# A change to a kernel

A Trainium2 kernel in raw Bass. Each change is traced through the code before it is run; then its result is given, and at the end why.

## The inputs

From the reference program:

~~~python
kernel_name = 'mk_conv_seq_d1_conv_nchw256_r4_8e952e'
~~~

The reference program's inputs, by name, type and shape:

~~~text
x: float32 [32, 64, 16, 16]
L0_conv_dw0_w: float32 [64, 1, 3, 3]
L0_conv_dw0_s: float32 [64]
L0_conv_dw0_b: float32 [64]
L0_conv_f0_w1: float32 [128, 64, 1, 1]
L0_conv_f0_s1: float32 [128]
L0_conv_f0_b1: float32 [128]
L0_conv_f0_w2: float32 [64, 128, 1, 1]
L0_conv_f0_s2: float32 [64]
L0_conv_f0_b2: float32 [64]
L0_conv_wq: float32 [64, 64]
L0_conv_wkv: float32 [128, 64]
L0_conv_pos: float32 [1, 49, 64]
L0_conv_scale_p: float32 [1, 1, 64]
L0_conv_dwc_w: float32 [16, 1, 5, 5]
L0_conv_dwc_b: float32 [16]
L0_conv_proj_w: float32 [64, 64]
L0_conv_proj_b: float32 [64]
L0_conv_dw1_w: float32 [64, 1, 3, 3]
L0_conv_dw1_s: float32 [64]
L0_conv_dw1_b: float32 [64]
L0_conv_f1_w1: float32 [128, 64, 1, 1]
L0_conv_f1_s1: float32 [128]
L0_conv_f1_b1: float32 [128]
L0_conv_f1_w2: float32 [64, 128, 1, 1]
L0_conv_f1_s2: float32 [64]
L0_conv_f1_b2: float32 [64]
~~~

## The kernel

This version passes the check below. Parts that the changes do not touch are left out, as marked.

~~~python
from contextlib import ExitStack
import numpy as np
# ... lines 3 to 9 stand in the diff
B, C, HW, HID = 32, 64, 16, 128
NH, HD, WR = 4, 16, 7
PX = HW * HW
NG = 8
GP = 2
GC = GP * PX
TOK = WR * HW
NT = 5
NS = 2 * NT
TC = 2 * C
GAP = PX + HW
RING = 3
# ... lines 22 to 31 stand in the diff
    for name, n in table:
        out[name] = (at, at + n)
        at += n
    return out, at
CCOL, CTOT = columns(CONSTS)
FCOL, FTOT = columns(FIRST)
WCOL, WTOT = columns(WEIGHTS)
def shape_constants():
    c = np.zeros((128, CTOT), np.float32)
    def put(name):
        a, b = CCOL[name]
        return c[:, a:b]
    put("ident")[:] = np.eye(128)
    tok = np.arange(128)
    band_ok = tok < TOK
    wx = np.minimum(tok % HW // WR, 2)
    n_band = tok // HW * WR + tok % HW - WR * wx
    pair, low = tok // 64, tok % 64
    bot_ok = low >= 32
    n_bot = (low // HW - 2) * WR + tok % HW - WR * wx
    same = wx[:, None] == wx[None]
    put("mask_band")[:] = same & band_ok[:, None] & band_ok[None]
    put("mask_bot")[:] = same & bot_ok[:, None] & bot_ok[None] & (pair[:, None] == pair[None])
    put("head_mask")[:] = (tok[:, None] % C // HD) == np.arange(NH)[None]
    put("win_band")[:] = (wx[:, None] == np.arange(3)[None]) & band_ok[:, None]
    for j in range(2):
# ... lines 58 to 69 stand in the diff
    for y_out in range(WR):
        for x_out in range(HW):
            for dy in range(5):
# ... lines 73 to 77 left out
class Count:
    def __init__(self, sem):
        self.sem, self.n = sem, 0
    def mark(self, ins):
        ins.then_inc(self.sem, 1)
        self.n += 1
        return self.n
def window_block_kernel(nc, x, first, weights, consts, matrix, x3_out, out):
    x_v = x.rearrange("(g i) (e c) h w -> g c (i e) (h w)", i=2 * GP, e=2)
    out_v = out.rearrange("(g j a) c h w -> g (a c) j (h w)", j=GP, a=2)
    with ExitStack() as ctx:
        def sb(name, *shape, dt=F32):
            return ctx.enter_context(nc.sbuf_tensor(name, list(shape), dt))
        def sem(name):
            return ctx.enter_context(nc.semaphore(name))
        ps = ctx.enter_context(nc.psum_tensor("ps", [128, 8 * 512], F32))
        def bank(k, n=1):
            return ps[:, 512 * k:512 * (k + n)]
        P_DW, P_H, P_QK, P_V = 0, 1, 3, 6
        cst = sb("cst", 128, CTOT)
        wts = sb("wts", 128, WTOT)
        fst = sb("fst", 128, FTOT)
        def cc(name, p=128):
            a, b = CCOL[name]
            return cst[0:p, a:b]
        def ww(name, p=128):
            a, b = WCOL[name]
            return wts[0:p, a:b]
        def ff(name, p=128):
            a, b = FCOL[name]
            return fst[0:p, a:b]
# ... lines 109 to 118 left out
        wqk = sb("wqk_bd", 128, 4, C)
        projc = sb("projc", 128, 1)
        sp = sb("sp", 128, 8, C)
        inv = sb("inv", 128, C)
        etile = sb("etile", 128, C)
# ... lines 124 to 132 stand in the diff
        t3 = sb("t3", 128, 2, NS, TC)
        s6 = sb("s6", 128, NS, TC)
        half2 = sb("half2", 128, 2 * NS, C // 2)
        nrm = sb("nrm", 128, 4, 20)
        foc = sb("foc", 128, 2, 20)
        kf = sb("kf", 128, NS, C)
# ... lines 139 to 145 left out
        qt = sb("qt", 128, GP, PX)
        y = sb("y", 128, NG, GC)
        tband = sb("tband", TOK, HD, TOK)
# ... lines 149 to 155 stand in the diff
        h_ps, h_ready, f_ps, res_ready = sem("h_ps"), sem("h_ready"), sem("f_ps"), sem("res_ready")
        qk_ps, v_ps, tq_ready, kraw_ready, tk_ready = sem("qk_ps"), sem("v_ps"), sem("tq_ready"), sem("kraw_ready"), sem("tk_ready")
        half2_ready, half6_ready = sem("half2_ready"), sem("half6_ready")
        sq_ready, t3_ready, s6_ready = sem("sq_ready"), sem("t3_ready"), sem("s6_ready")
        ratio_ready, foc_ready, kf_ready = sem("ratio_ready"), sem("foc_ready"), sem("kf_ready")
        v_ready, vm_ready = sem("v_ready"), sem("vm_ready")
        kv_ps, kv_ready, ks_ps, prod_ready, q2_ready = sem("kv_ps"), sem("kv_ready"), sem("ks_ps"), sem("prod_ready"), sem("q2_ready")
        qt_ps, qt_ready, y_ps, y_ready = sem("qt_ps"), sem("qt_ready"), sem("y_ps"), sem("y_ready")
# ... lines 164 to 194 stand in the diff
        def taps_of(m, tile, dx):
            v = xr[:, m % RING, :, 0:PX]
            v = v.rearrange("p (j t) n -> p t j n", j=GP) if m < NG else v.rearrange("p (t j) n -> p t j n", j=GP)
            v = v[:, tile].rearrange("p j (h w) -> p j h w", w=HW)
            return v[:, :, :, max(dx, 0):HW + min(dx, 0)]
        @block.sync
# ... lines 201 to 210 stand in the diff
                eng.dma_start(at[64:96, :, 0:PX - HW], x_v[m][:, :, HW:PX]).then_inc(xr_in[m % RING], 16)
            def spread(m):
                g = m - NG
                eng.wait_ge(x3_ready, g + 1)
                eng.wait_ge(dw_ps, m - RING + 1)
                eng.dma_start(x3_out[g], x3[:, g % 2, :, :].rearrange("p j n -> p (j n)")).then_inc(x3_stored, 16)
                eng.wait_ge(x3_stored, 16 * (g + 1))
                at = xr[:, m % RING, :, :].rearrange("p (t j) n -> p t (j n)", j=GP)
                n = GP * GAP
                src = x3_out[g].rearrange("(t c) n -> c t n", c=32)
                eng.dma_start(at[32:64], src).then_inc(xr_in[m % RING], 16)
                eng.dma_start(at[0:32, :, HW:n], src[:, :, 0:n - HW]).then_inc(xr_in[m % RING], 16)
                eng.dma_start(at[64:96, :, 0:n - HW], src[:, :, HW:n]).then_inc(xr_in[m % RING], 16)
# ... lines 224 to 238 stand in the diff
        def _(eng):
            eng.memset(x3[:, :, :, PX:GAP], 0.0).then_inc(zeroed, 1)
            eng.memset(wqk[:, :, :], 0.0).then_inc(zeroed, 1)
            eng.wait_ge(c_in, 16)
            def cubes(g):
# ... lines 244 to 247 left out
                eng.tensor_tensor(t3[:, g % 2, :, :], sq[:, :, :], tqk[:, g % 2, :, :], ALU.mult).then_inc(t3_ready, 1)
            def halves2(g):
# ... lines 250 to 253 left out
                eng.tensor_tensor(half2[:, :, :], halves[:, :, 0:C // 2], halves[:, :, C // 2:C], ALU.add).then_inc(half2_ready, 1)
# ... lines 255 to 258 left out
            def mask_band(g):
# ... lines 260 to 262 left out
                for w in range(3):
                    last = eng.tensor_scalar(vmb[:, w, :, :], vband[:, g, :, :], cc("win_band")[:, w:w + 1], 0.0,
                                             ALU.mult, ALU.add)
                last.then_inc(vm_ready, 1)
            def mask_bot(g):
                eng.wait_ge(v_ready, 2 * (g + 1))
                if g >= 1:
                    eng.wait_ge(kv_ps, g)
                for w in range(6):
                    last = eng.tensor_scalar(vmt[:, w, :, :], vbot[:, g, :, :], cc("win_bot")[:, w:w + 1], 0.0,
                                             ALU.mult, ALU.add)
                last.then_inc(vm_ready, 1)
            for g in range(NG):
                cubes(g)
                halves2(g)
                halves6(g)
                mask_bot(g)
# ... lines 280 to 286 stand in the diff
                if m >= 2:
                    eng.wait_ge(res_ready, m - 1)
                eng.activation(x1[:, m % 2, :], dw_bank(m), ACT.Identity, bias=ff(f"dw{s}b")).then_inc(x1_ready, 1)
            def hidden(m):
                s = m // NG
                for a in range(2):
                    eng.wait_ge(h_ps, 2 * m + a + 1)
                    if m >= 2 and a == 0:
                        eng.wait_ge(f_ps, m - 1)
                    eng.activation(hid[:, m % 2, a, :], bank(P_H + a), ACT.Relu,
                                   bias=ff(f"f{s}b1")).then_inc(h_ready, 1)
            def take_v(g):
                eng.wait_ge(v_ps, g + 1)
                src = ps[:, 512 * P_V:512 * P_V + 1024].rearrange("p (a n) -> p a n", a=2)
                eng.activation(vband[:, g, :, :].rearrange("p (t a) c -> p a t c", a=2),
                               src[:, :, 0:4 * C].rearrange("p a (t c) -> p a t c", c=C), ACT.Copy).then_inc(v_ready, 1)
                eng.activation(vbot[:, g, :, :], src[:, :, 4 * C:5 * C], ACT.Copy).then_inc(v_ready, 1)
            def squares(g):
                eng.wait_ge(tq_ready, g + 1)
                eng.wait_ge(tk_ready, g + 1)
                if g >= 1:
                    eng.wait_ge(ratio_ready, g)
                eng.activation(sq[:, :, :], tqk[:, g % 2, :, :], ACT.Square).then_inc(sq_ready, 1)
            def sixth(g):
                eng.wait_ge(t3_ready, g + 1)
                if g >= 1:
                    eng.wait_ge(ratio_ready, g)
                eng.activation(s6[:, :, :], t3[:, g % 2, :, :], ACT.Square).then_inc(s6_ready, 1)
            def ratio(g):
                eng.wait_ge(ratio_ready, g + 1)
                eng.activation(foc[:, g % 2, :], nrm[:, 3, :], ACT.Sqrt).then_inc(foc_ready, 1)
            def take_qt(g):
                eng.wait_ge(qt_ps, g + 1)
                eng.activation(qt[:, :, :], bank(P_V).rearrange("p (j n) -> p j n", j=GP), ACT.Copy).then_inc(qt_ready, 1)
            def take_kv(g):
                eng.wait_ge(kv_ps, g + 1)
                if g >= 1:
                    eng.wait_ge(y_ps, g)
                src = ps[:, 512 * P_QK:512 * P_QK + 1536].rearrange("p (k n) -> p k n", k=3)[:, :, 0:384]
                for h in range(NH):
                    last = eng.activation(kv[:, :, :].rearrange("p (k s) c -> p k (s c)", k=3)[:, :, h:384:NH],
                                          src[:, :, h:384:NH], ACT.Copy, scale=cc("head_mask")[:, h:h + 1])
                last.then_inc(kv_ready, 1)
            def take_y(g):
                eng.wait_ge(y_ps, g + 1)
                eng.activation(y[:, g, :], bank(P_V + 1), ACT.Copy).then_inc(y_ready, 1)
            def take_fm(c):
                eng.wait_ge(fm_ps, c + 1)
                half, part = chunk(c)
                if part < 4:
                    src = bank(FM_BANK[c])[0:TOK].rearrange("p (d s h) -> p s d h", d=4, h=NH)
                    dst = fmband[:, 32 * half:32 * half + 32, 16 * part:16 * part + 16]
                else:
# ... lines 340 to 392 stand in the diff
                        last = eng.matmul(dst[:, :, max(-dx, 0):HW - max(dx, 0)], dwst[:, s, tile % 2, dx + 1, :],
                                          taps_of(m, tile, dx), start=(dx == 0), stop=(dx == 1))
                last.then_inc(dw_ps, 1)
            def ffn1(m):
                s = m // NG
# ... lines 398 to 409 stand in the diff
            def ffn2(m):
                s = m // NG
                for a in range(2):
                    eng.wait_ge(h_ready, 2 * m + a + 1)
                    last = eng.matmul(dw_bank(m)[64 * a:64 * a + 64], w2t[:, s, :], hid[:, m % 2, a, :], start=True, stop=True)
                last.then_inc(f_ps, 1)
# ... lines 416 to 422 stand in the diff
                for t in range(4):
                    at = PX * (t % 2) + TOK * (t // 2)
                    for a in range(2):
                        p = slice(64 * a, 64 * a + 64)
                        o = 512 * (P_QK + a) + TC * t
                        eng.matmul(ps[:, o:o + TC], x2[p, g, at:at + 128], wqk[p, 2 * a:2 * a + 2, :],
                                   start=True, stop=True)
                for j in range(GP):
                    at, o = PX * j + PX - 64, 512 * (P_QK + 2)
                    last = eng.matmul(ps[64 * j:64 * j + 64, o:o + 2 * TC], x2[:, g, at:at + 64],
# ... lines 433 to 442 stand in the diff
                    at = PX * (t % 2) + TOK * (t // 2)
                    for a in range(2):
                        p = slice(64 * a, 64 * a + 64)
                        o = 512 * (P_V + a) + C * t
                        eng.matmul(ps[:, o:o + C], x2[p, g, at:at + 128], ww("wv")[p], start=True, stop=True)
                for j in range(GP):
                    at = PX * j + PX - 64
                    for a in range(2):
                        p = slice(64 * a, 64 * a + 64)
                        o = 512 * (P_V + a) + 4 * C
                        last = eng.matmul(ps[64 * j:64 * j + 64, o:o + C], x2[p, g, at:at + 64], ww("wv")[p],
                                          start=True, stop=True)
                last.then_inc(v_ps, 1)
# ... lines 456 to 461 stand in the diff
                for t in range(4):
                    b, j = divmod(t, 2)
# ... lines 464 to 467 left out
                for a in range(2):
                    o = 512 * (P_QK + 2)
                    last = eng.matmul(ps[64 * a:64 * a + 64, o:o + 384], kf[:, 8 + a, :],
                                      vmt[:, :, a, :], start=True, stop=True)
# ... lines 472 to 490 stand in the diff
                v = bank(P_V).rearrange("p (j n) -> p j n", j=GP)
                eng.transpose(v[:, :, PX - 64:PX], q2[:, 8:10, :].rearrange("p s c -> p (s c)"), ident)
                for t in range(4):
                    b, j = divmod(t, 2)
                    last = eng.transpose(v[:, j, TOK * b:TOK * b + TOK], q2[0:TOK, 2 * t:2 * t + 2, :].rearrange("p s c -> p (s c)"), cc("ident", TOK)[:, 0:TOK])
                last.then_inc(qt_ps, 1)
            def attend(g):
                eng.wait_ge(kv_ready, g + 1)
                eng.wait_ge(qt_ready, g + 1)
                for j in range(GP):
                    for wy in range(3):
                        for wx in range(3):
                            slot = (6 * j + 3 * wy + wx if wy < 2 else 12 + 3 * j + wx)
                            ry, rx = slice(WR * wy, min(WR * wy + WR, HW)), slice(WR * wx, min(WR * wx + WR, HW))
                            for a in range(2):
# ... lines 506 to 509 left out
                                last = eng.matmul(dst, kv[p, slot, :], src, start=True, stop=True)
                last.then_inc(y_ps, 1)
            def window_conv(c):
# ... lines 513 to 516 left out
                if same:
                    eng.wait_ge(fm_ready, same[-1] + 1)
                eng.wait_ge(v_ready, 8 * (half + 1))
                gs = slice(4 * half, 4 * half + 4)
                out_ps = bank(FM_BANK[c])
                if part < 4:
                    for d in range(4):
                        dc = 4 * part + d
                        last = eng.matmul(out_ps[0:TOK, 128 * d:128 * d + 128], tband[:, dc, :],
                                          vband[0:TOK, gs, :, NH * dc:NH * dc + NH].rearrange("p g s h -> p (g s) h"),
                                          start=True, stop=True)
                else:
                    for dc in range(HD):
                        for p in (slice(32, 64), slice(96, 128)):
                            last = eng.matmul(out_ps[p, 32 * dc:32 * dc + 32], tbot[p, dc, :],
                                              vbot[p, gs, :, NH * dc:NH * dc + NH].rearrange("p g s h -> p (g s) h"),
# ... lines 533 to 540 stand in the diff
                eng.transpose(v[:, :, PX - 64:PX], fmbot[:, 2 * g:2 * g + 2, :].rearrange("p s c -> p (s c)"), ident)
                for t in range(4):
                    b, j = divmod(t, 2)
                    s = 8 * g + 2 * t
                    last = eng.transpose(v[:, j, TOK * b:TOK * b + TOK],
                                         fmband[:, s:s + 2, :].rearrange("p s c -> p (s c)"), cc("ident", TOK)[:, 0:TOK])
                last.then_inc(tp_ps, 1)
            def project(g):
                eng.wait_ge(ysum_ready, g + 1)
                if g >= 1:
# ... lines 551 to 599 stand in the diff
            def link(ins):
                eng.wait_ge(dve_step, step.mark(ins))
            def spread_taps(s):
                link(eng.tensor_tensor(dwr[:, s, :, :], ff(f"dw{s}w", 96).rearrange("p (e x) -> p e x", e=2),
# ... lines 604 to 609 left out
            def residual(m):
                s, g = divmod(m, NG)
                eng.wait_ge(f_ps, m + 1)
                eng.wait_ge(x1_ready, m + 1)
                dst = x2[:, g, :] if s == 0 else y[:, g, :]
                eng.scalar_tensor_tensor(dst, dw_bank(m), ff(f"f{s}b2"), x1[:, m % 2, :], ALU.add, ALU.add)\
                   .then_inc(res_ready, 1)
            def qk_src():
                return ps[:, 512 * P_QK:512 * P_QK + NS * TC].rearrange("p (s n) -> p s n", s=NS)
            def q_t(g):
                eng.wait_ge(qk_ps, g + 1)
                if g >= 2:
                    eng.wait_ge(t3_ready, g - 1)
                eng.scalar_tensor_tensor(tqk[:, g % 2, :, 0:C], qk_src()[:, :, 0:C], 0.0,
                                         etile[:, :].unsqueeze(1).broadcast_to([128, NS, C]), ALU.max, ALU.add)\
                   .then_inc(tq_ready, 1)
            def k_raw(g):
                eng.wait_ge(qk_ps, g + 1)
                if g >= 1:
                    eng.wait_ge(tk_ready, g)
                eng.tensor_tensor(kraw[:, :, :], qk_src()[:, :, C:TC], pose[:, :, :], ALU.add).then_inc(kraw_ready, 1)
            def k_t(g):
                eng.wait_ge(kraw_ready, g + 1)
                if g >= 2:
                    eng.wait_ge(t3_ready, g - 1)
                    eng.wait_ge(sq_ready, g - 1)
                eng.scalar_tensor_tensor(tqk[:, g % 2, :, C:TC], kraw[:, :, :], 0.0,
                                         etile[:, :].unsqueeze(1).broadcast_to([128, NS, C]), ALU.max, ALU.add)\
                   .then_inc(tk_ready, 1)
            def norm2(g):
                eng.wait_ge(half2_ready, g + 1)
                step.mark(eng.tensor_reduce(nrm[:, 0, :], half2[:, :, :], AX_X, ALU.add))
            def norm6(g):
                eng.wait_ge(half6_ready, g + 1)
                link(eng.tensor_reduce(nrm[:, 1, :], s6[:, :, :].rearrange("p s (k c) -> p (s k) c", c=C)[:, :, 0:C // 2], AX_X, ALU.add))
                link(eng.reciprocal(nrm[:, 2, :], nrm[:, 1, :]))
                eng.tensor_tensor(nrm[:, 3, :], nrm[:, 0, :], nrm[:, 2, :], ALU.mult).then_inc(ratio_ready, 1)
            def ratio_of(g, qk, n):
                f = foc[:, g % 2, :].rearrange("p (s k) -> p s k", k=2)[:, :, qk]
                return f.unsqueeze(2).broadcast_to([128, NS, n])
            def k_focus(g):
# ... lines 651 to 657 stand in the diff
                eng.tensor_tensor(q2[:, :, :], ps[:, o:o + NS * C].rearrange("p (s c) -> p s c", s=NS),
                                  t3[:, g % 2, :, 0:C], ALU.mult).then_inc(prod_ready, 1)
            def q_scale(g):
# ... lines 661 to 670 left out
            def q_final(g):
# ... lines 672 to 679 left out
                eng.tensor_tensor(q2[:, 8:10, :].rearrange("p s (h c) -> p s h c", c=HD),
                                  t3[:, g % 2, 8:10, 0:C].rearrange("p s (h c) -> p s h c", c=HD),
                                  r[:, 32:40, :].rearrange("p (s h) c -> p s h c", h=NH), ALU.mult).then_inc(q2_ready, 1)
            def add_fm(g):
                eng.wait_ge(tp_ps, g + 1)
                eng.wait_ge(y_ready, g + 1)
                eng.tensor_tensor(y[:, g, :], y[:, g, :], turn_bank(g), ALU.add).then_inc(ysum_ready, 1)
            def attended(g):
                m = NG + g
# ... lines 689 to 696 stand in the diff
            eng.memset(xr[0:32, :, :, 0:HW], 0.0).then_inc(xr_zero, 1)
            eng.memset(xr[64:96, :, :, PX - HW:PX], 0.0).then_inc(xr_zero, 1)
            def scale_ffn(s):
                eng.tensor_tensor(w1t[:, s, :], ww(f"w1_{s}"), ww(f"f{s}s1"), ALU.mult)
# ... lines 701 to 710 stand in the diff
            link(eng.tensor_scalar(sp[:, 5, :], sp[:, 2, :], 1.0, None, ALU.subtract))
            link(eng.tensor_scalar(sp[:, 6, :], sp[:, 5, :], 0.0, None, ALU.is_equal))
# ... lines 713 to 735 stand in the diff
            link(eng.tensor_tensor(kpad[:, 3, :], kpad[:, 2, :], kpad[:, 2, :], ALU.mult))
            link(eng.tensor_reduce(kpn[:, 0:1], kpad[:, 3, :], AX_X, ALU.add))
            link(eng.tensor_tensor(kpad[:, 4, :], kpad[:, 2, :], kpad[:, 3, :], ALU.mult))
            link(eng.tensor_tensor(kpad[:, 3, :], kpad[:, 4, :], kpad[:, 4, :], ALU.mult))
# ... lines 740 to 792 stand in the diff
    f = {k.replace("L0_conv_", ""): np.ascontiguousarray(v) for k, v in inputs.items()}
    dt = f["x"].dtype
    consts, tokens = shape_constants()
    order = np.arange(C).reshape(NH, HD).T.ravel()
    w, first = np.zeros((128, WTOT), dt), np.zeros((128, FTOT), dt)
    def put(name, value, times=1):
        a, b = WCOL[name] if name in WCOL else FCOL[name]
        value = value.reshape(value.shape[0], -1)
        for k in range(times):
            n = value.shape[0]
            (w if name in WCOL else first)[n * k:n * k + n, a:a + value.shape[1]] = value
# ... lines 804 to 822 left out
    proj = np.zeros((2, C, 2, C), dt)
# ... lines 824 to 834 left out
~~~

## The check

Each version is built for the chip and then run in the instruction-level simulator with its race detector on. The run must end, and the outputs must be finite and agree with the reference within bounds. A version can fail by a data race, a semaphore race, a deadlock, NaN or inf, wrong values, a read of memory that it has not written, or a refusal by the build. The simulator fills memory that was never written with NaN and refuses most reads of bytes that still belong to an earlier tile.

## Change 1, to the kernel above

~~~diff
--- before.py
+++ after.py
@@ -3,7 +3,6 @@
 import concourse.bass as bass
 from concourse import mybir
 F32 = mybir.dt.float32
-BF16 = mybir.dt.bfloat16
 ALU = mybir.AluOpType
 ACT = mybir.ActivationFunctionType
 AX_X = mybir.AxisListType.X
@@ -22,10 +21,10 @@
 TILES = 4
 EPS = 1e-6
 CONSTS = [("ident", 128), ("mask_band", 128), ("mask_bot", 128), ("head_mask", NH),
-          ("win_band", 3), ("win_bot", 6), ("pad_sum", 96), ("pad_of", 256)]
+          ("win_band", 3), ("win_bot", 6), ("pad_sum", 128)]
 FIRST = [("eye3", 32), ("dw0w", 6), ("dw0s", 2), ("dw0b", 1), ("dw1w", 6), ("dw1s", 2), ("dw1b", 1),
-         ("f0b1", 1), ("f0b2", 1), ("f1b1", 1), ("f1b2", 1), ("dwcb", 1), ("projb", 1)]
-WEIGHTS = [("w1_0", 128), ("f0s1", 128), ("w2_0", C), ("f0s2", C), ("scale", C), ("wqk", 128), ("wv", C),
+         ("f0b1", 1), ("f0b2", 1), ("f1b1", 1), ("f1b2", 1), ("dwcb", 1), ("projb", 1), ("scale", C)]
+WEIGHTS = [("w1_0", 128), ("f0s1", 128), ("w2_0", C), ("f0s2", C), ("wqk", 128), ("wv", C),
            ("postok", 2 * C), ("pos", C), ("proj", 128), ("w1_1", 128), ("f1s1", 128), ("w2_1", C), ("f1s2", C)]
 def columns(table):
     at, out = 0, {}
@@ -58,12 +57,11 @@
         put("win_bot")[:, 3 * j:3 * j + 3] = (wx[:, None] == np.arange(3)[None]) & (bot_ok & (pair == j))[:, None]
     n = np.arange(WR * WR)
     right, below = n % WR >= 2, n // WR >= 2
-    for part in (0, 32, 64):
-        for kind, padding in enumerate([right, below, right | below]):
-            put("pad_sum")[0:WR * WR, part + kind] = padding
-        put("pad_of")[part, 0:128] = band_ok & (wx == 2)
-        put("pad_of")[part + 1, 128:256] = bot_ok & (wx < 2)
-        put("pad_of")[part + 2, 128:256] = bot_ok & (wx == 2)
+    for row, padding in ((TOK, right), (0, below), (1, right | below)):
+        put("pad_sum")[0:WR * WR, row] = padding
+    put("mask_band")[TOK] = band_ok & (wx == 2)
+    put("mask_bot")[0] = bot_ok & (wx < 2)
+    put("mask_bot")[1] = bot_ok & (wx == 2)
     return c, [np.where(ok, n_of, 0) for n_of, ok in ((n_band, band_ok), (n_bot, bot_ok))]
 def window_matrix(w):
     t = np.zeros((TOK, HD, TOK), w.dtype)
@@ -124,9 +122,6 @@
         pose = sb("pose", 128, NS, C)
         kpad = sb("kpad", 49, 6, C)
         kpn = sb("kpn", 49, 4)
-        padr = sb("padr", 96, C)
-        padrhs = sb("padrhs", 96, 8, C, dt=BF16)
-        pad_of = sb("pad_of", 96, 2, 128, dt=BF16)
         tqk = sb("tqk", 128, 2, NS, TC)
         kraw = sb("kraw", 128, NS, C)
         sq = sb("sq", 128, NS, TC)
@@ -149,7 +144,7 @@
         tbot = sb("tbot", 128, HD, 32)
         fmband = sb("fmband", TOK, NG * 8, C)
         fmbot = sb("fmbot", 128, NG * 2, C)
-        f_in, w_in, c_in, t_in = sem("f_in"), sem("w_in"), sem("c_in"), sem("t_in")
+        f_in, w1_in, w2_in, c_in, t_in = sem("f_in"), sem("w1_in"), sem("w2_in"), sem("c_in"), sem("t_in")
         xr_in = [sem(f"xr_in{k}") for k in range(RING)]
         zeroed, xr_zero = sem("zeroed"), sem("xr_zero")
         x3_ready, dw_ps, x1_ready = sem("x3_ready"), sem("dw_ps"), sem("x1_ready")
@@ -164,31 +159,29 @@
         fm_ps, fm_ready = sem("fm_ps"), sem("fm_ready")
         tp_ps, ysum_ready, pj_ps = sem("tp_ps"), sem("ysum_ready"), sem("pj_ps")
         stored = sem("stored")
-        exp_ready, ln_ready, pad_root = sem("exp_ready"), sem("ln_ready"), sem("pad_root")
+        exp_ready, ln_ready, pad_root, warmed = sem("exp_ready"), sem("ln_ready"), sem("pad_root"), sem("warmed")
         projc_ps, pads_ps, projc_read = sem("projc_ps"), sem("pads_ps"), sem("projc_read")
         abs_ready, u_ready, taps_ready, ffn_ready = sem("abs_ready"), sem("u_ready"), sem("taps_ready"), sem("ffn_ready")
-        qk_ready, pad_ratio, pads_focused, set_up = sem("qk_ready"), sem("pad_ratio"), sem("pads_focused"), sem("set_up")
+        qk_ready, pad_ratio, pads_focused = sem("qk_ready"), sem("pad_ratio"), sem("pads_focused")
         x3_stored = sem("x3_stored")
         dve_step, pads_taken = sem("dve_step"), sem("pads_taken")
         FM_SLOTS = {4: [0, 1, 2, 3, 4], 8: [5, 6, 7, 8, 9]}
         FM_BANK = [1, 2, 1, 2, 1, 1, 2, 1, 2, 1]
         FM_PARTS = [2, 0, 1, 3, 4, 0, 2, 3, 1, 4]
-        SLOTS = 2 * NG
-        LATE = NG + 2
-        LEAD = 3
-        DW_BANK = [0] * LATE + [7, 0, 5, 6, 7, 0]
+        LAST = NG + 1
+        AHEAD = 2
+        FM_FIRST = 5
+        DW_BANK = [0, 7] + [0] * 10 + [5, 6, 7, 0]
         def chunk(c):
             return c // 5, FM_PARTS[c]
         def chunks_before(n):
             return sum(len(chunks) for slot, chunks in FM_SLOTS.items() if slot < n)
         def dw_bank(m):
             return bank(DW_BANK[m])
-        def bank_before(m):
-            return max((k for k in range(m) if DW_BANK[k] == DW_BANK[m]), default=-1)
         def turn_bank(g):
-            return bank(1 if g < 5 else 3)
+            return bank(1 if g < NG - 1 else 3)
         def project_bank(g):
-            return bank(2 if g < 5 else 4)
+            return bank(2 if g < NG - 1 else 4)
         def loads(m):
             return 48 * len(range(m % RING, m + 1, RING))
         block = ctx.enter_context(nc.Block())
@@ -201,10 +194,8 @@
         def _(eng):
             eng.dma_start(fst[:, :], first).then_inc(f_in, 16)
             def load(m):
-                if m == 0:
-                    eng.wait_ge(xr_zero, 2)
-                if m >= 1:
-                    eng.wait_ge(dw_ps, max(m - RING + 1, 1))
+                if m >= RING:
+                    eng.wait_ge(dw_ps, m - RING + 1)
                 at = xr[:, m % RING, :, :]
                 eng.dma_start(at[32:64, :, 0:PX], x_v[m]).then_inc(xr_in[m % RING], 16)
                 eng.dma_start(at[0:32, :, HW:PX], x_v[m][:, :, 0:PX - HW]).then_inc(xr_in[m % RING], 16)
@@ -224,15 +215,23 @@
             def store(g):
                 eng.wait_ge(res_ready, NG + g + 1)
                 eng.dma_start(out_v[g], y[:, g, :].rearrange("p (j n) -> p j n", j=GP)).then_inc(stored, 16)
+            half = WCOL["f0s2"][1]
             load(0)
-            eng.dma_start(wts[:, :], weights).then_inc(w_in, 16)
-            for m in range(1, NG):
+            eng.dma_start(wts[:, 0:half], weights[:, 0:half]).then_inc(w1_in, 16)
+            load(1)
+            eng.dma_start(wts[:, half:WTOT], weights[:, half:WTOT]).then_inc(w2_in, 16)
+            for m in range(2, NG):
                 load(m)
-            for g in range(NG):
+            spread(NG)
+            for g in range(1, 5):
                 spread(NG + g)
-                if g >= LEAD:
-                    store(g - LEAD)
-            for g in range(NG - LEAD, NG):
+                if g < 4:
+                    store(g - 1)
+            spread(NG + 5)
+            spread(NG + 6)
+            store(3)
+            spread(NG + 7)
+            for g in range(4, NG):
                 store(g)
             eng.wait_ge(stored, 16 * NG)
         @block.gpsimd
@@ -280,7 +279,6 @@
                 mask_band(g)
         @block.scalar
         def _(eng):
-            eng.dma_start(cst[:, :], consts).then_inc(c_in, 16)
             def widened(m):
                 s = m // NG
                 eng.wait_ge(dw_ps, m + 1)
@@ -340,53 +338,71 @@
                     src = bank(FM_BANK[c]).rearrange("p (d s h) -> p s d h", d=HD, h=NH)
                     dst = fmbot[:, 8 * half:8 * half + 8, :]
                 eng.activation(dst.rearrange("p s (d h) -> p s d h", h=NH), src, ACT.Copy).then_inc(fm_ready, 1)
-            eng.wait_ge(c_in, 16)
+            eng.wait_ge(f_in, 16)
             eng.wait_ge(abs_ready, 1)
             eng.activation(sp[:, 1, :], sp[:, 0, :], ACT.Exp, scale=-1.0).then_inc(exp_ready, 1)
             eng.wait_ge(u_ready, 1)
             eng.activation(sp[:, 3, :], sp[:, 2, :], ACT.Ln).then_inc(ln_ready, 1)
+            eng.wait_ge(w1_in, 16)
+            eng.dma_start(cst[:, :], consts).then_inc(c_in, 16)
             widened(0)
             hidden(0)
-            eng.wait_ge(dw_ps, 1)
+            widened(1)
+            hidden(1)
+            squares(0)
+            widened(2)
+            take_v(0)
+            hidden(2)
+            eng.wait_ge(pad_ratio, 1)
+            eng.activation(kpn[:, 2:3], kpn[:, 3:4], ACT.Sqrt).then_inc(pad_root, 1)
+            sixth(0)
+            widened(3)
+            hidden(3)
+            ratio(0)
             eng.dma_start(tband[:, :, :], matrix).then_inc(t_in, 16)
             eng.dma_start(tbot[32:64, :, :], matrix[0:32, :, 0:32]).then_inc(t_in, 16)
             eng.dma_start(tbot[96:128, :, :], matrix[0:32, :, 0:32]).then_inc(t_in, 16)
-            eng.wait_ge(pad_ratio, 1)
-            eng.activation(kpn[:, 2:3], kpn[:, 3:4], ACT.Sqrt).then_inc(pad_root, 1)
-            for n in range(1, LATE):
+            eng.wait_ge(c_in, 16)
+            for n in range(2, LAST):
                 g1, g2 = n - 1, n - 2
-                if g1 < NG:
-                    squares(g1)
-                widened(n)
-                if g1 < NG:
-                    take_v(g1)
-                if 0 <= g2:
-                    take_kv(g2)
-                hidden(n)
-                if 0 <= g2:
-                    take_qt(g2)
-                if g1 < NG:
-                    sixth(g1)
+                squares(g1)
+                widened(n + AHEAD)
+                take_v(g1)
+                take_kv(g2)
+                hidden(n + AHEAD)
+                take_qt(g2)
+                sixth(g1)
                 for k in FM_SLOTS.get(n, []):
                     take_fm(k)
-                if g1 < NG:
-                    ratio(g1)
-                if 0 <= g2:
-                    take_y(g2)
-            widened(LATE)
-            for n in range(LATE, SLOTS):
-                if n + 1 < SLOTS:
-                    widened(n + 1)
-                hidden(n)
+                ratio(g1)
+                take_y(g2)
+            widened(LAST + AHEAD)
+            take_kv(NG - 1)
+            take_qt(NG - 1)
+            hidden(LAST + AHEAD)
+            take_y(NG - 1)
+            for m in range(LAST + AHEAD + 1, 2 * NG):
+                widened(m)
+                hidden(m)
         @block.tensor
         def _(eng):
             def conv(m):
                 s = m // NG
                 eng.wait_ge(xr_in[m % RING], loads(m))
-                if DW_BANK[m] == 7 and bank_before(m) < 0:
+                if m == 0:
+                    eng.wait_ge(xr_zero, 2)
+                elif m == 2:
+                    eng.wait_ge(res_ready, 1)
+                elif 2 < m < 12:
+                    eng.wait_ge(res_ready, m)
+                elif m == 12:
+                    eng.wait_ge(kv_ready, NG)
+                elif m == 13:
+                    eng.wait_ge(qt_ready, NG)
+                elif m == 14:
                     eng.wait_ge(y_ready, NG)
-                elif bank_before(m) >= 0:
-                    eng.wait_ge(res_ready, bank_before(m) + 1)
+                elif m == 15:
+                    eng.wait_ge(res_ready, 12)
                 for dx in (0, -1, 1):
                     for tile in range(TILES):
                         dst = dw_bank(m)[32 * tile:32 * tile + 32].rearrange("p (r w) -> p r w", w=HW)
@@ -398,12 +414,15 @@
                 eng.wait_ge(x1_ready, m + 1)
                 if m >= 1:
                     eng.wait_ge(h_ready, 2 * m)
-                if m == 2:
-                    eng.wait_ge(pads_taken, 1)
-                if m > min(FM_SLOTS):
-                    eng.wait_ge(fm_ready, chunks_before(m))
-                if 0 <= m + LEAD - NG < 5:
-                    eng.wait_ge(x3_ready, m + LEAD - NG + 1)
+                n = m - AHEAD
+                if n > min(FM_SLOTS):
+                    eng.wait_ge(fm_ready, chunks_before(n))
+                if FM_FIRST <= n < LAST:
+                    eng.wait_ge(x3_ready, n - FM_FIRST + 1)
+                elif n == LAST:
+                    eng.wait_ge(x3_ready, 6)
+                elif n == LAST + 1:
+                    eng.wait_ge(x3_ready, 7)
                 for a in range(2):
                     p = slice(64 * a, 64 * a + 64)
                     eng.matmul(bank(P_H + a), w1t[p, s, :], x1[p, m % 2, :], start=True, stop=True).then_inc(h_ps, 1)
@@ -416,7 +435,6 @@
             def project_qk(g):
                 if g == 0:
                     eng.wait_ge(qk_ready, 1)
-                    eng.wait_ge(projc_read, 1)
                 eng.wait_ge(res_ready, g + 1)
                 if g >= 2:
                     eng.wait_ge(kv_ready, g - 1)
@@ -433,10 +451,12 @@
                                       wqk[:, :, :].rearrange("p s c -> p (s c)"), start=True, stop=True)
                 last.then_inc(qk_ps, 1)
             def pad_sums():
+                eng.wait_ge(c_in, 16)
                 eng.wait_ge(pads_focused, 1)
-                eng.wait_ge(h_ready, 4)
-                eng.matmul(bank(P_H)[0:96, 0:64], cc("pad_sum", 49), kpad[:, 5, :], start=True, stop=True).then_inc(pads_ps, 1)
+                eng.matmul(bank(5)[:, 448:512], cc("pad_sum", 49), kpad[:, 5, :], start=True, stop=True).then_inc(pads_ps, 1)
             def project_v(g):
+                if g == 0:
+                    eng.wait_ge(res_ready, 2)
                 if g >= 1:
                     eng.wait_ge(prod_ready, g)
                 for t in range(4):
@@ -456,6 +476,8 @@
             def key_value(g):
                 eng.wait_ge(kf_ready, g + 1)
                 eng.wait_ge(vm_ready, 2 * (g + 1))
+                if g == 0:
+                    eng.wait_ge(projc_read, 1)
                 if g + 1 < NG:
                     eng.wait_ge(kraw_ready, g + 2)
                     eng.wait_ge(tq_ready, g + 2)
@@ -472,19 +494,14 @@
                 last.then_inc(kv_ps, 1)
             def key_sum(g):
                 eng.wait_ge(kf_ready, g + 1)
-                if g == 0:
-                    eng.wait_ge(set_up, 1)
                 eng.wait_ge(v_ready, 2 * (g + 1))
                 if g >= 1:
                     eng.wait_ge(qt_ready, g)
                     eng.wait_ge(y_ready, g)
                 o = 512 * P_V
-                eng.matmul(ps[:, o:o + 512], cc("mask_band"), kf[:, 0:8, :].rearrange("p s c -> p (s c)"), start=True, stop=False)
-                eng.matmul(ps[:, o:o + 512], pad_of[:, 0, :], padrhs[:, :, :].rearrange("p s c -> p (s c)"),
-                           start=False, stop=True)
-                eng.matmul(ps[:, o + 512:o + 640], cc("mask_bot"), kf[:, 8:10, :].rearrange("p s c -> p (s c)"), start=True, stop=False)
-                eng.matmul(ps[:, o + 512:o + 640], pad_of[:, 1, :],
-                           padrhs[:, 0:2, :].rearrange("p s c -> p (s c)"), start=False, stop=True).then_inc(ks_ps, 1)
+                eng.matmul(ps[:, o:o + 512], cc("mask_band"), kf[:, 0:8, :].rearrange("p s c -> p (s c)"), start=True, stop=True)
+                eng.matmul(ps[:, o + 512:o + 640], cc("mask_bot"), kf[:, 8:10, :].rearrange("p s c -> p (s c)"),
+                           start=True, stop=True).then_inc(ks_ps, 1)
             def turn_q(g):
                 eng.wait_ge(q2_ready, g + 1)
                 eng.wait_ge(v_ready, 2 * min(g + 2, NG))
@@ -533,8 +550,14 @@
                                               start=True, stop=True)
                 last.then_inc(fm_ps, 1)
             def turn_fm(g):
-                eng.wait_ge(fm_ready, chunks_before(g + NG - LEAD))
-                eng.wait_ge(h_ready, 2 * (g + NG - LEAD))
+                if g < 4:
+                    eng.wait_ge(fm_ready, chunks_before(g + FM_FIRST))
+                    eng.wait_ge(h_ready, 2 * (g + FM_FIRST + AHEAD))
+                elif g == NG - 1:
+                    eng.wait_ge(kv_ready, NG)
+                else:
+                    eng.wait_ge(fm_ready, 10)
+                    eng.wait_ge(h_ready, 24 if g == 6 else 22)
                 if g >= 1:
                     eng.wait_ge(ysum_ready, g)
                 v = turn_bank(g).rearrange("p (j n) -> p j n", j=GP)
@@ -551,49 +574,71 @@
                     eng.wait_ge(x3_ready, g)
                 eng.matmul(project_bank(g), ww("proj"), y[:, g, :],
                            start=True, stop=True).then_inc(pj_ps, 1)
+            eng.wait_ge(zeroed, 2)
+            zeros = wqk[:, :, :].rearrange("p s c -> p (s c)")
+            for k in range(7):
+                last = eng.matmul(bank(P_H + 1)[:, 0:256], zeros[:, 0:128], zeros, start=True, stop=True)
+            last.then_inc(warmed, 1)
             eng.wait_ge(taps_ready, 1)
             conv(0)
             eng.wait_ge(ffn_ready, 1)
             ffn1(0)
-            eng.matmul(bank(3)[:, 0:1], ww("proj"), ff("dwcb"), start=True, stop=True).then_inc(projc_ps, 1)
+            conv(1)
             ffn2(0)
-            eng.wait_ge(c_in, 16)
-            for n in range(1, LATE):
-                g1, g2, c = n - 1, n - 2, n + LEAD - NG
-                if g1 < NG:
+            ffn1(1)
+            eng.wait_ge(w2_in, 16)
+            project_qk(0)
+            eng.matmul(bank(5)[:, 447:448], ww("proj"), ff("dwcb"), start=True, stop=True).then_inc(projc_ps, 1)
+            ffn2(1)
+            conv(2)
+            ffn1(2)
+            project_v(0)
+            ffn2(2)
+            pad_sums()
+            project_qk(1)
+            conv(3)
+            ffn1(3)
+            ffn2(3)
+            for n in range(2, LAST):
+                g1, g2, c = n - 1, n - 2, n - FM_FIRST
+                if n > 2:
                     project_qk(g1)
                 if 0 <= c:
                     turn_fm(c)
-                if 0 <= g2:
-                    key_sum(g2)
-                conv(n)
-                if g1 < NG:
-                    project_v(g1)
+                key_sum(g2)
+                conv(n + AHEAD)
+                project_v(g1)
                 if 0 <= c:
                     project(c)
-                if 0 <= g2:
-                    key_value(g2)
-                ffn1(n)
-                if 0 <= g2:
-                    turn_q(g2)
-                ffn2(n)
-                if n == 1:
-                    pad_sums()
+                key_value(g2)
+                ffn1(n + AHEAD)
+                turn_q(g2)
+                ffn2(n + AHEAD)
                 for k in FM_SLOTS.get(n, []):
                     window_conv(k)
-                if 0 <= g2:
-                    attend(g2)
-            conv(LATE)
-            for n in range(LATE, SLOTS):
-                c = n + LEAD - NG
-                if c < NG:
-                    turn_fm(c)
-                if n + 1 < SLOTS:
-                    conv(n + 1)
-                ffn1(n)
-                if c < NG:
-                    project(c)
-                ffn2(n)
+                attend(g2)
+            turn_fm(4)
+            key_sum(7)
+            project(4)
+            turn_fm(5)
+            conv(11)
+            project(5)
+            key_value(7)
+            turn_q(7)
+            ffn1(11)
+            attend(7)
+            ffn2(11)
+            turn_fm(6)
+            conv(12)
+            project(6)
+            turn_fm(7)
+            ffn1(12)
+            project(7)
+            for m in range(12, 2 * NG - 1):
+                conv(m + 1)
+                ffn2(m)
+                ffn1(m + 1)
+            ffn2(2 * NG - 1)
         @block.vector
         def _(eng):
             step = Count(dve_step)
@@ -651,7 +696,10 @@
                 eng.wait_ge(foc_ready, g + 1)
                 if g >= 1:
                     eng.wait_ge(kv_ps, g)
-                eng.tensor_tensor(kf[:, :, :], t3[:, g % 2, :, C:TC], ratio_of(g, 1, C), ALU.mult).then_inc(kf_ready, 1)
+                f = ratio_of(g, 1, C)
+                for p, slots in ((slice(0, TOK), slice(0, 8)), (slice(32, 64), slice(8, 10)), (slice(64, 128), slice(8, 10))):
+                    last = eng.tensor_tensor(kf[p, slots, :], t3[p, g % 2, slots, C:TC], f[p, slots], ALU.mult)
+                last.then_inc(kf_ready, 1)
             def q_dot(g):
                 eng.wait_ge(ks_ps, g + 1)
                 o = 512 * P_V
@@ -689,8 +737,8 @@
                 eng.wait_ge(pj_ps, g + 1)
                 if g == 0:
                     eng.wait_ge(zeroed, 1)
-                else:
-                    eng.wait_ge(xr_in[(m - 2) % RING], loads(m - 2))
+                elif g >= 2:
+                    eng.wait_ge(x3_stored, 16 * (g - 1))
                 eng.scalar_tensor_tensor(x3[:, g % 2, :, 0:PX], project_bank(g).rearrange("p (j n) -> p j n", j=GP),
                                          projc[:, 0:1], x2[:, g, :].rearrange("p (j n) -> p j n", j=GP),
                                          ALU.add, ALU.add).then_inc(x3_ready, 1)
@@ -701,10 +749,8 @@
                 eng.tensor_tensor(w2t[:, s, :], ww(f"w2_{s}"), ww(f"f{s}s2"), ALU.mult).then_inc(ffn_ready, 1)
             eng.wait_ge(f_in, 16)
             spread_taps(0).then_inc(taps_ready, 1)
-            eng.wait_ge(w_in, 16)
-            link(eng.tensor_scalar(sp[:, 4, :], ww("scale"), -1.0, None, ALU.mult))
-            eng.tensor_tensor(sp[:, 0, :], ww("scale"), sp[:, 4, :], ALU.max).then_inc(abs_ready, 1)
-            scale_ffn(0)
+            link(eng.tensor_scalar(sp[:, 4, :], ff("scale"), -1.0, None, ALU.mult))
+            eng.tensor_tensor(sp[:, 0, :], ff("scale"), sp[:, 4, :], ALU.max).then_inc(abs_ready, 1)
             eng.wait_ge(exp_ready, 1)
             eng.tensor_scalar(sp[:, 2, :], sp[:, 1, :], 1.0, None, ALU.add).then_inc(u_ready, 1)
             eng.wait_ge(u_ready, 1)
@@ -713,23 +759,30 @@
             link(eng.tensor_tensor(sp[:, 5, :], sp[:, 5, :], sp[:, 6, :], ALU.add))
             link(eng.reciprocal(sp[:, 5, :], sp[:, 5, :]))
             link(eng.tensor_tensor(sp[:, 5, :], sp[:, 5, :], sp[:, 1, :], ALU.mult))
+            eng.wait_ge(w1_in, 16)
+            scale_ffn(0)
             eng.wait_ge(ln_ready, 1)
             link(eng.tensor_tensor(sp[:, 6, :], sp[:, 3, :], sp[:, 6, :], ALU.add))
             link(eng.tensor_tensor(sp[:, 6, :], sp[:, 6, :], sp[:, 5, :], ALU.mult))
-            link(eng.scalar_tensor_tensor(sp[:, 7, :], ww("scale"), 0.0, sp[:, 6, :], ALU.max, ALU.add))
+            link(eng.scalar_tensor_tensor(sp[:, 7, :], ff("scale"), 0.0, sp[:, 6, :], ALU.max, ALU.add))
             link(eng.reciprocal(inv[:, :], sp[:, 7, :]))
-            eng.wait_ge(zeroed, 2)
+            link(eng.tensor_scalar(etile[:, :], inv[:, :], EPS, None, ALU.mult))
+            eng.wait_ge(warmed, 1)
+            eng.wait_ge(w2_in, 16)
             for a in range(2):
                 p = slice(64 * a, 64 * a + 64)
                 last = eng.tensor_tensor(wqk[p, 2 * a:2 * a + 2, :], ww("wqk")[p].rearrange("p (s c) -> p s c", s=2),
                                          inv[p].unsqueeze(1).broadcast_to([64, 2, C]), ALU.mult)
             last.then_inc(qk_ready, 1)
+            residual(0)
             for kind, slots in ((0, slice(0, 8)), (1, slice(8, 10))):
                 n = slots.stop - slots.start
-                eng.tensor_tensor(pose[:, slots, :], ww("postok")[:, C * kind:C * kind + C].unsqueeze(1).broadcast_to([128, n, C]),
-                                  inv[:, :].unsqueeze(1).broadcast_to([128, n, C]), ALU.mult)
-            link(eng.tensor_scalar(etile[:, :], inv[:, :], EPS, None, ALU.mult))
-            residual(0)
+                link(eng.tensor_tensor(pose[:, slots, :], ww("postok")[:, C * kind:C * kind + C].unsqueeze(1).broadcast_to([128, n, C]),
+                                       inv[:, :].unsqueeze(1).broadcast_to([128, n, C]), ALU.mult))
+            k_raw(0)
+            q_t(0)
+            k_t(0)
+            residual(1)
             link(eng.tensor_tensor(kpad[:, 0, :], ww("pos", 49), inv[0:49, :], ALU.mult))
             link(eng.tensor_scalar(kpad[:, 1, :], ww("pos", 49), 0.0, EPS, ALU.max, ALU.add))
             link(eng.tensor_tensor(kpad[:, 2, :], kpad[:, 1, :], inv[0:49, :], ALU.mult))
@@ -740,53 +793,56 @@
             link(eng.tensor_reduce(kpn[:, 1:2], kpad[:, 3, :], AX_X, ALU.add))
             link(eng.reciprocal(kpn[:, 1:2], kpn[:, 1:2]))
             eng.tensor_tensor(kpn[:, 3:4], kpn[:, 0:1], kpn[:, 1:2], ALU.mult).then_inc(pad_ratio, 1)
+            residual(2)
+            eng.wait_ge(pad_root, 1)
+            eng.tensor_scalar(kpad[:, 5, :], kpad[:, 4, :], kpn[:, 2:3], None, ALU.mult).then_inc(pads_focused, 1)
+            k_raw(1)
+            q_t(1)
+            k_t(1)
             eng.wait_ge(projc_ps, 1)
-            eng.tensor_tensor(projc[:, :], bank(3)[:, 0:1], ff("projb"), ALU.add).then_inc(projc_read, 1)
-            def take_pad_sums():
-                eng.wait_ge(pads_ps, 1)
-                eng.tensor_copy(padr[:, :], bank(P_H)[0:96, 0:64]).then_inc(pads_taken, 1)
-                eng.wait_ge(pads_taken, 1)
-            def pads():
-                eng.wait_ge(c_in, 16)
-                eng.tensor_copy(pad_of[:, :, :], cc("pad_of", 96).rearrange("p (k n) -> p k n", k=2))
-                link(eng.tensor_copy(padrhs[:, 0, :], padr[:, :]))
-                for rest in ((32, 64), (64,)):
-                    for at in rest:
-                        p = slice(at, at + 32)
-                        link(eng.tensor_tensor(padr[p, :], padr[p, :], padrhs[p, 0, :], ALU.subtract))
-                        link(eng.tensor_copy(padrhs[p, 0, :], padr[p, :]))
-                for s in range(1, 8):
-                    last = eng.tensor_copy(padrhs[:, s, :], padrhs[:, 0, :])
-                last.then_inc(set_up, 1)
-            for n in range(1, SLOTS):
-                g1, g2, c = n - 1, n - 2, n + LEAD - NG
-                if g1 < NG:
+            eng.tensor_tensor(projc[:, :], bank(5)[:, 447:448], ff("projb"), ALU.add).then_inc(projc_read, 1)
+            norm2(0)
+            eng.wait_ge(pads_ps, 1)
+            eng.tensor_copy(kf[96:128, 0:8, :], bank(5)[96:128, 448:512].unsqueeze(1).broadcast_to([32, 8, C]))
+            eng.tensor_copy(kf[0:32, 8:10, :], bank(5)[0:32, 448:512].unsqueeze(1).broadcast_to([32, 2, C])).then_inc(pads_taken, 1)
+            residual(3)
+            norm6(0)
+            eng.wait_ge(pads_taken, 1)
+            k_focus(0)
+            for n in range(2, LAST):
+                g1, g2, c = n - 1, n - 2, n - FM_FIRST
+                if n > 2:
                     k_raw(g1)
                     q_t(g1)
                     k_t(g1)
-                if 0 <= c < NG:
+                if 0 <= c:
                     add_fm(c)
-                if n == 1:
-                    eng.wait_ge(pad_root, 1)
-                    eng.tensor_scalar(kpad[:, 5, :], kpad[:, 4, :], kpn[:, 2:3], None, ALU.mult).then_inc(pads_focused, 1)
-                if n == 2:
-                    take_pad_sums()
-                    pads()
                 if n == 3:
                     spread_taps(1).then_inc(taps_ready, 1)
                     scale_ffn(1)
-                if 0 <= g2 < NG:
-                    q_dot(g2)
-                    q_scale(g2)
-                    q_final(g2)
-                if 0 <= c < NG:
+                q_dot(g2)
+                q_scale(g2)
+                q_final(g2)
+                if 0 <= c:
                     attended(c)
-                if g1 < NG:
-                    norm2(g1)
-                residual(n)
-                if g1 < NG:
-                    norm6(g1)
-                    k_focus(g1)
+                norm2(g1)
+                residual(n + AHEAD)
+                norm6(g1)
+                k_focus(g1)
+            add_fm(4)
+            q_dot(7)
+            q_scale(7)
+            q_final(7)
+            attended(4)
+            add_fm(5)
+            attended(5)
+            residual(11)
+            add_fm(6)
+            attended(6)
+            add_fm(7)
+            attended(7)
+            for m in range(12, 2 * NG):
+                residual(m)
 def kernel(**inputs):
     import concourse.bacc as bacc
     from concourse.bass_utils import run_bass_kernel_spmd
~~~

### Trace

1. Hunks in order.
- `BF16` removed; `pad_sum` widens to 128 columns, `pad_of` goes; `scale` moves from `WEIGHTS` to `FIRST`.
- Pad rows move into `mask_band[TOK]`, `mask_bot[0]`, `mask_bot[1]`.
- `padr`, `padrhs`, `pad_of` removed; `w_in` splits into `w1_in`, `w2_in`; `warmed` added, `set_up` removed.
- `DW_BANK = [0, 7] + [0] * 10 + [5, 6, 7, 0]`; `turn_bank`, `project_bank` switch at g=7.
- `load` drops `eng.wait_ge(xr_zero, 2)` and waits on `dw_ps` only for m >= 3; new order of loads, spreads and stores.
- Scalar: the `cst` DMA moves later; prologue unrolled; the loop runs two stages ahead.
- `conv` gains `wait_ge(xr_zero, 2)` and a table of bank waits; `project_qk` drops `wait_ge(projc_read, 1)`; `ffn1`, `pad_sums` (bank 5, columns 448:512), `project_v`, `key_value`, `key_sum`, `turn_fm` get new waits or operands.
- Tensor: seven warm-up matmuls into bank 2, new order.
- Vector: `k_focus` split in three, `attended` waits on `x3_stored`, pad sums copied into `kf`, new order.

2. The dropped `xr_zero` wait. Do the memsets overlap the loads? The memsets write `xr[0:32, :, :, 0:HW]` (columns 0:16) and `xr[64:96, :, :, PX - HW:PX]` (240:256). `load` writes `at[0:32, :, HW:PX]` (16:256), `at[64:96, :, 0:PX - HW]` (0:240) and partitions 32:64. The bytes are disjoint. `conv(0)` now waits `xr_zero >= 2` before reading. `spread(8)` overwrites those columns only after `x3_ready`, far later. Closed.

3. The `xr_in` semaphores. `load(1)` and `load(2)` now start early, each on its own semaphore. Slot 0: `load(3)` waits `dw_ps >= 1`, which follows the wait `xr_in[0] >= 48` in `conv(0)`, so later increments cannot fill that count. `spread(m)` waits `dw_ps >= m - 2` likewise.

4. Early progress. Vector: `f_in`, taps, `abs_ready`; scalar: Exp, `u_ready`, Ln, `w1_in`, `cst` DMA. Tensor: `zeroed >= 2`, warm-up, `warmed`. Vector waits `warmed` and then writes `wqk`, so the warm-up reads are ordered before that write. GpSimd waits `c_in` and then runs `cubes(0)`. The warm-up and `ffn1(0)` both write bank 2 from TensorE; the Trainium skill, TensorE page, states that matmuls start and end in program order. `residual(0)` needs `ffn2(0)`, which precedes `project_qk(0)`. `project_v(0)` waits `res_ready >= 2`, since `residual(1)` reads bank 7. `pad_sums` waits `pads_focused`: scalar reaches the Sqrt after `hidden(2)` and `pad_ratio`, both available. No cycle.

5. Bank 5, columns 447:512. `bank(5)` is `P_QK + 2`. `project_qk` writes columns 0:256 of it; `k_raw` and `q_t` read `qk_src()`, 1280 columns from bank 3, so columns 0:256 of bank 5. Tensor order:
`project_qk(0)` ending in `then_inc(qk_ps, 1)`, then `eng.matmul(bank(5)[:, 447:448], ww("proj"), ff("dwcb"), ...)`.
Vector `k_raw(0)` waits only `qk_ps >= 1` and reads bank 5. Does anything order it with the `projc` matmul? The matmul waits on nothing beyond `project_qk(0)`, and vector waits on `projc_ps` only after `k_t(1)`. Before `k_raw(0)` vector has `residual(0)` and the `pose` links, none tied to `projc_ps`. All 128 partitions are written, so the quadrants coincide. The Trainium skill, PSUM page, says two engines in one bank and quadrant collide even at disjoint columns. This pair is unordered on every schedule: a PSUM bank conflict, in the first attention group.

6. The other new accesses to bank 5. `pad_sums` waits `pads_focused`, raised after `k_raw(0)` and `q_t(0)` on vector, and it precedes `project_qk(1)`, which `k_raw(1)` waits on; that pair is ordered. The `projc` read and the two `kf` copies come after `k_raw(1)`; the next TensorE write of bank 5 is `key_value(0)`, waiting `kf_ready >= 1`, after `pads_taken`. `project_qk(1)` writes bank 3-5 after `pads_focused`, so after the reads of group 0. Every `start=True` clears bits only, so the data in 447:512 stays. The finding of step 5 stands alone here.

7. `kf` writes. The first copy writes `kf[96:128, 0:8]`; `k_focus(0)` writes partitions 0:112 of the same slots. Only the second copy carries `pads_taken`, and `k_focus(0)` follows `wait_ge(pads_taken, 1)`. The Trainium skill, PSUM page, gives VectorE a strict FIFO queue; the increment on the later copy covers the earlier. Partition starts 0, 32, 64, 96 are quadrant starts, and both SBUF inputs share `p`. Coverage: slots 0:8 get 0:112 and 96:128; slots 8:10 get 0:32, 32:64, 64:128. All of `kf` is written. `key_sum` values: partition 112 holds the `right` sum, 113:128 zeros; `mask_band` row 112 selects it. `key_value` meets row 112 with `win_band`, zero there.

8. Reads of `cst`. TensorE waits `c_in` inside `pad_sums`, before `key_sum`, `turn_q`. Scalar waits `c_in` before `take_kv(0)`. The `tband` wait on `t_in` lies in lines left out.

9. `ww("scale")` to `ff("scale")`. `put` picks `first` when the name is absent from `WCOL`; the call itself is left out. Vector reads after `f_in`. `ww("postok")`, `ww("pos")`, `w1_1` follow `w2_in` on vector; `ww("proj")`, `ww("wv")` follow it on tensor.

10. Banks in the loop. `conv(m)` for 2<m<12 waits `res_ready >= m`, freeing bank 0. `conv(2)` waits 1, `residual(0)`. `ffn1(m)` into bank 2 waits `x3_ready >= n - 4`, the read of `project(c)`; bank 1's `add_fm(c)` precedes it. `turn_fm(g)` waits `h_ready >= 2(g+7)`: g=0, n=5, 14 covers `hidden(6)`, the last. `window_conv` at n=8 into bank 2 follows `ffn1(10)`, which waited `x3_ready >= 4`. Tail: `turn_fm(6)` waits 24 (`hidden(11)`), `ffn1(11)` waits 6, `ffn1(12)` waits 7. `conv(13)` on bank 6 also follows `attend(7)`; `q_dot(7)` precedes `turn_q(7)`. `conv(12)` on bank 5 waits `kv_ready >= 8`. `project(7)` on bank 4 follows the same wait.

11. Sync against the rest. `conv(8)` at n=6 needs `spread(8)`, from `attended(0)` at n=5. `store(0)` waits `res_ready >= 9`, `residual(8)` at n=6, before `spread(10)` needed at n=8. `attended(g)` waits `x3_stored >= 16(g-1)`; each `x3_out` store is waited by sync before the next issues, and the next issues after `x3_ready`, which follows the vector wait for g-1; store g, however, needs `attended(g)`, and vector waits for store g-2 inside `attended(g)`, while store g-1 may already be incrementing. Sync issues store g-1 only after its own wait for store g-2 passed, so the count 16(g-1) is met only by stores 0 to g-2. A semaphore fault here is at most possible, and late. `store(3)` waits `residual(11)`, reached before `spread(15)` is needed. No cycle.

12. Weighing. The `projc` matmul into bank 5 is unordered with the VectorE reads `k_raw(0)` and `q_t(0)` of the same bank; this holds on every schedule and is met in the prologue, before the `x3_stored` question of step 11. The forecast is a data race by PSUM bank conflict.

Verdict before the run: it fails with a data race (chance of passing: 27 in 100).

### Result

The version failed with a data race.

~~~text
PsumBankConflict: PSUM bank conflict (core 0): DVE READ(ps) and the earlier PE WRITE(ps) both use PSUM bank 5, partitions 0-31, and nothing orders them: the earlier instruction is PE instruction #48 and engine DVE is only synchronized with PE instructions through #47.
Prior Instruction I-728 :  PE Matmult out=[dt.float32@ps_set+3007:[[4096, 128], [1, 1]]] in=[dt.float32@fst_set+54:[[120, 128], [1, 1]], dt.float32@wts_set+768:[[1280, 128], [1, 128]]] start_tensor_calc=True stop_tensor_calc=True tile_size=(128, 128) tile_position=(0, 0)  update:S[projc_ps]++1
Current Instruction I-2015 : DVE TensorTensor wait:S[qk_ps]>=1 out=[dt.float32@kraw_set:[[640, 128], [1, 640]]] in=[dt.float32@ps_set+1600:[[4096, 128], [128, 10], [1, 64]], dt.float32@pose_set:[[640, 128], [1, 640]]] op=AluOpType.add  update:S[kraw_ready]++1
~~~

## Trying a fix

Step 5 found this fault: PE instruction #48 is the `projc` matmul, whose output at element 3007 is `bank(5)[:, 447:448]`. `k_raw(0)` waits only for `qk_ps>=1`, which covers PE through #47. Issuing that matmul before `project_qk(0)` puts it under the same count.

~~~diff
--- before.py
+++ after.py
@@ -588,6 +588,6 @@
             ffn1(1)
             eng.wait_ge(w2_in, 16)
+            eng.matmul(bank(5)[:, 447:448], ww("proj"), ff("dwcb"), start=True, stop=True).then_inc(projc_ps, 1)
             project_qk(0)
-            eng.matmul(bank(5)[:, 447:448], ww("proj"), ff("dwcb"), start=True, stop=True).then_inc(projc_ps, 1)
             ffn2(1)
             conv(2)
~~~

The `qk_ps` increment now follows the `projc` matmul in TensorE order, so `k_raw(0)` and `q_t(0)` are ordered after it. `w2_in` still precedes it. `project_qk(0)` clears the written-bits of bank 5 but writes only columns 0:256, so column 447 keeps its data. No wait is added, and the moved matmul carries no wait and only moves earlier, hence no new cycle. The remaining risk is a later fault that this one hid, in the reordered loop, the tail or left-out lines. Chance of passing: 83 in 100.

The patched version passed the check.

The run confirms that placing the `projc` matmul before `project_qk(0)` orders bank 5 for the check, and no second fault showed; the patched version was not run on a chip. The patch cures the fault. It adds no wait and gives up only the matmul's place behind `project_qk(0)`, whose matmuls now queue after it. A `wait_ge(projc_ps, 1)` on vector before `k_raw(0)` would be another place to mend.

## Why change 1 failed

The deciding rule is in the message and in the Trainium skill, "PSUM — Partial Sum Buffer": two engines in one bank and quadrant at once collide even at disjoint columns, giving status 1004 and wrong reads. A chip is therefore exposed too (not run).

In the kernel before the change this matmul wrote bank 3 ahead of `project_qk(0)`, which waited `projc_read`.

The trace in hindsight. Step 5 decided it. Step 6 holds: the `projc` read and the copies follow `k_raw(1)`, which waited `qk_ps >= 2` and so follows `project_qk(1)`, and at n=2 the order is `key_sum(0)`, `conv(4)`, `project_v(1)`, `key_value(0)`, of which only the last writes bank 5. Steps 8 and 9 rested on left-out lines (`t_in` wait, the `put` call). Step 11 left a semaphore fault open, but its own order excludes one: sync issues the store of g-1 after it has waited for the increments that `attended(g)` counts, and an increment ordered after the counted ones is safe. The patched version keeps that wait and passed.

To carry over. When a small matmul is moved into spare columns of a PSUM bank that another engine reads or writes, check that semaphores order it with every access by that engine to that bank and quadrant; disjoint columns do not protect it, and a wait on the preceding matmul does not cover it.
